# A change to a kernel

A Trainium2 kernel in raw Bass. Each change is traced through the code before it is run; then its result is given, and at the end why.

## The inputs

From the reference program:

~~~python
kernel_name = 'mk_macaron_d1_jaxref_r8_cc437e'
_drawn_inputs = setup_inputs
def setup_inputs(seed: int=0):
    np.random.seed(seed)
    _w = jnp.asarray
    def _L0_attn_setup():
        import jax, jax.numpy as jnp
        import numpy as np
        B, S, HID, NH, BS = (1, 256, 128, 16, 64)
        D = HID // NH
        THRESH = 0.01
        SCALE = D ** (-0.5)
        key = jax.random.key(seed)
        ks = jax.random.split(key, 5)
        wscale = 1.0 / np.sqrt(HID)
        x = jax.random.normal(ks[0], (B, S, HID), dtype=jnp.float32)
        wq = jax.random.normal(ks[1], (HID, HID), dtype=jnp.float32) * wscale
        wk = jax.random.normal(ks[2], (HID, HID), dtype=jnp.float32) * wscale
        wv = jax.random.normal(ks[3], (HID, HID), dtype=jnp.float32) * wscale
        wo = jax.random.normal(ks[4], (HID, HID), dtype=jnp.float32) * wscale
        return {'x': x, 'wq': wq, 'wk': wk, 'wv': wv, 'wo': wo}
    _L0_attn_in = _L0_attn_setup()
    def _L0_ffn_setup():
        import jax, jax.numpy as jnp
        import numpy as np
        TOPK = 4
        key = jax.random.key(seed)
        ks = jax.random.split(key, 9)
        B, T, D = (4, 256, 128)
        E, H = (32, 128)
        HS = H * TOPK
        s = lambda k, shape, fan: jax.random.normal(k, shape, dtype=jnp.float32) / np.sqrt(fan)
        return {'x': jax.random.normal(ks[0], (B, T, D), dtype=jnp.float32), 'router_w': s(ks[1], (E, D), D), 'router_bias': jnp.zeros((E,), dtype=jnp.float32), 'gate_w': s(ks[2], (E, H, D), D), 'up_w': s(ks[3], (E, H, D), D), 'down_w': s(ks[4], (E, D, H), H), 'sgate_w': s(ks[5], (HS, D), D), 'sup_w': s(ks[6], (HS, D), D), 'sdown_w': s(ks[7], (D, HS), HS)}
    _L0_ffn_in = _L0_ffn_setup()
    _d = {'L0_attn_x': _L0_attn_in['x'], 'L0_attn_wq': _L0_attn_in['wq'], 'L0_attn_wk': _L0_attn_in['wk'], 'L0_attn_wv': _L0_attn_in['wv'], 'L0_attn_wo': _L0_attn_in['wo'], 'L0_ffn_router_w': _L0_ffn_in['router_w'], 'L0_ffn_router_bias': _L0_ffn_in['router_bias'], 'L0_ffn_gate_w': _L0_ffn_in['gate_w'], 'L0_ffn_up_w': _L0_ffn_in['up_w'], 'L0_ffn_down_w': _L0_ffn_in['down_w'], 'L0_ffn_sgate_w': _L0_ffn_in['sgate_w'], 'L0_ffn_sup_w': _L0_ffn_in['sup_w'], 'L0_ffn_sdown_w': _L0_ffn_in['sdown_w']}
    _x0 = _d['L0_attn_x']
    _d['L0_attn_x'] = jax.random.normal(jax.random.fold_in(jax.random.key(seed), 1), (8, 512, 128), dtype=_x0.dtype)
    del _x0
    return _d
def setup_inputs(seed=0):
    import zlib
    import numpy as np
    out = dict(_drawn_inputs(seed))
    spreads = {'L0_ffn_router_bias': (0.0, 0.1)}
    factors = {}
    for name, (base, spread) in spreads.items():
        noise = np.random.default_rng([zlib.crc32(name.encode()), seed]).standard_normal(out[name].shape)
        drawn = base * np.exp(spread * noise) if base else spread * noise
        out[name] = jnp.asarray(drawn.astype(out[name].dtype))
    for name, factor in factors.items():
        out[name] = (out[name] * factor).astype(out[name].dtype)
    return out
~~~

## The kernel

This version passes the check below. Parts that the changes do not touch are left out, as marked.

~~~python
import concourse.bass as bass
from concourse import mybir
from contextlib import ExitStack
FP32 = mybir.dt.float32
BF16 = mybir.dt.bfloat16
U32 = mybir.dt.uint32
I32 = mybir.dt.int32
ALU = mybir.AluOpType
ACT = mybir.ActivationFunctionType
AX = mybir.AxisListType.X
P = 128
D = 128
NH, HD = 16, 8
BS = 64
# ... lines 15 to 18 left out
E, K, H, HS = 32, 4, 128, 512
# ... lines 20 to 27 left out
    def link(self, ins):
        self.mark(ins)
        self.engine.wait_ge(self.sem, self.n + self.off)
# ... lines 31 to 38 left out
        self.index, self.slot, self.round = k + 2 * i, k % 2, k // 2 + i
    def plus(self, d):
        return Batch(self.k + d, self.i)
def build(nc, x, wqkv, wo, rw, rb, wgu, wd, sg, su, sd, out):
    T = x.shape[0]
    NB = T // 4
    CH = 2
    CT = T // CH
    TG = CT // 4
    BLK = (CT * P * K + E * (P - 1)) // P
    BLK += -BLK % 8
    GR = BLK // 4
    ctx = ExitStack()
    with ctx:
# ... lines 53 to 58 left out
        qk_parts = [nc.dram_tensor(f"qk_parts{s}", [6, NH * HD, 512], BF16).ap() for s in range(2)]
        mask_rows = [nc.dram_tensor(f"mask_rows{s}", [NH * 8, 512], BF16).ap() for s in range(2)]
        max_rows = [nc.dram_tensor(f"max_rows{s}", [3 * NH, 512], BF16).ap() for s in range(2)]
        X = sb("X", [P, T, D])
        wqkv_s = sb("wqkv_s", [P, 3 * D])
# ... lines 64 to 66 left out
        wgu_s = sb("wgu_s", [P, E * 2 * H])
        wd_s = sb("wd_s", [P, E * D])
# ... lines 69 to 72 left out
        identb = sb("identb", [P, P], BF16)
# ... lines 74 to 81 left out
        eps_c = sb("eps_c", [P, 1])
# ... lines 83 to 98 left out
        O = [arena_o[:, 4608 * s:4608 * (s + 1)].rearrange("p (h i j c) -> p h i j c", h=NH, i=4, j=8)
# ... lines 100 to 114 left out
        mv = sb("mv", [P, CT, 2])
        rstd = sb("rstd", [P, CT])
# ... lines 117 to 139 left out
        ids = [sb(f"ids{c}", [1, GR], I32) for c in range(CH)]
        XG = [sb("XG0", [P, 512])[:, :], beside_xn.take(512)]
        XG = [g.rearrange("p (b d) -> p b d", b=4) for g in XG]
        XT = [sb("XT0", [P, 512]), beside_xn.take(512)]
# ... lines 144 to 146 left out
        HT = [sb(f"HT{s}", [P, 512]) for s in range(2)]
        YG = [sb(f"YG{s}", [P, 4, D]) for s in range(2)]
        SHT = [work_g.take(2048).rearrange("p (j n) -> p j n", j=4) for s in range(2)]
        xa = XG[0]
        xaT = XT[0]
        qk_hi, qk_mid, qk_lo = ([in_g.take(256, BF16) for n in range(2)] for _ in range(3))
        rest = [HT[0], HT[1]]
        bsum = sb("bsum", [P, 2, 8])
        kmd = in_g.take(128).rearrange("p (h j) -> p h j", h=NH)
        mbt = in_g.take(256, BF16)
# ... lines 157 to 159 left out
        tmp = in_n.take(512).rearrange("p (i h j) -> p i h j", i=4, h=NH)
# ... lines 161 to 173 left out
        AO = YG[1][:, :, :].rearrange("p i (h d) -> p i h d", h=NH)
# ... lines 175 to 178 left out
        def bank(n):
            return banks[:, n, :]
# ... lines 181 to 210 left out
        e_tx = sem("e_tx")
# ... lines 212 to 218 left out
        e_yc = sem("e_yc")
        e_st = [sem(f"e_st{s}") for s in range(2)]
# ... lines 221 to 224 left out
        a_stat = sem("a_stat")
        a_sqrt = sem("a_sqrt")
        a_xa = sem("a_xa")
        a_tx = sem("a_tx")
        a_xt = sem("a_xt")
        a_qk = sem("a_qk")
        a_hi = sem("a_hi")
        a_rest = sem("a_rest")
        a_sum = sem("a_sum")
        a_parts = sem("a_parts")
        a_nat = sem("a_nat")
        a_natc = sem("a_natc")
# ... lines 237 to 241 left out
        a_mnc = sem("a_mnc")
        a_dw = sem("a_dw")
        a_stk = [sem(f"a_stk{s}") for s in range(2)]
        a_a = sem("a_a")
        a_ar = sem("a_ar")
        a_mp = sem("a_mp")
        a_mt = sem("a_mt")
        a_mtc = sem("a_mtc")
# ... lines 250 to 263 left out
        t_kr = sem("t_kr")
        t_w = sem("t_w")
        t_ao = sem("t_ao")
# ... lines 267 to 269 left out
        t_x = sem("t_x")
# ... lines 271 to 279 left out
        def _(sp):
            for c in range(CH):
                sp.dma_start(X[:, c * CT:(c + 1) * CT, :], x[c * CT:(c + 1) * CT].rearrange("t p d -> p t d")).then_inc(s_x[c], 16)
            for dst, src in ((rw_s, rw), (rb_s, rb.rearrange("(a e) -> a e", a=1).to_broadcast([P, E])),
                             (sg_s, sg), (su_s, su), (wqkv_s, wqkv), (wo_s, wo)):
                sp.dma_start(dst[:, :], src).then_inc(s_w, 16)
            sp.dma_start(sd_s[:, :, :], sd).then_inc(s_w, 16)
            sp.wait_ge(s_zt, 1)
            for c in range(CH):
                for n in range(BLK // 16):
                    sp.dma_start(XS[c][n * 16 * P:(n + 1) * 16 * P, :].rearrange("(b p) d -> p b d", p=P),
                                 zero_t.rearrange("p (b d) -> p b d", d=D)).then_inc(s_zero, 16)
            sp.dma_start(wgu_s[:, :], wgu).then_inc(s_we, 16)
            sp.dma_start(wd_s[:, :], wd).then_inc(s_we, 16)
            def load_group(c, q, g, s):
                src = XS[c][bass.ds(g * 512, 512), :].rearrange("(b p) d -> p b d", p=P)
                sp.dma_start(XG[s][:, :, :], src).then_inc(e_xg[s], 16)
            def store_group(c, q, g, s):
                sp.wait_ge(e_yc, q * GR + g + 1)
                dst = YS[c][bass.ds(g * 512, 512), :].rearrange("(b p) d -> p b d", p=P)
                sp.dma_start(dst, YG[s][:, :, :]).then_inc(e_st[s], 16)
            def ffn(f):
                for c in range(CH):
                    q = CH * f + c
                    sp.wait_ge(e_scat[c], (f + 1) * CT * K * 16)
                    for s in range(2):
# ... lines 306 to 319 stand in the diff
                for par in range(2):
                    dst = KS[s][64 * par + 48:64 * par + 56, :].rearrange("p (a n) -> p a n", n=512)
                    sp.dma_start(dst, key_block[:, :].unsqueeze(1).to_broadcast([8, 8, 512])).then_inc(a_cdma, 16)
                    dst = KS[s][64 * par + 56:64 * par + 59, :].rearrange("p (a n) -> p a n", n=512)
# ... lines 324 to 329 stand in the diff
                    sp.wait_ge(a_mw, 16 * (a.index + 1))
                    for par in range(2):
                        src = max_rows[a.slot].rearrange("(m h) n -> m h n", m=3)[:, par::2, :]
# ... lines 333 to 342 stand in the diff
                    if "B" in what:
                        sp.wait_ge(a_pv, NH * (b.index + 1))
                    for n, (stack, terms) in enumerate(((QS, (0, 0, 0, 1, 1, 2)), (KS, (0, 1, 2, 0, 1, 0)))):
                        for par in range(2):
                            for row, m in enumerate(terms):
                                src = qk_parts[c.slot][3 * n + m].rearrange("(h d) n -> d h n", d=HD)[:, par::2, :]
                                p0 = 64 * par + HD * row
                                dst = stack[c.slot][p0:p0 + HD, :].rearrange("p (a n) -> p a n", n=512)
                                sp.dma_start(dst, src).then_inc(a_stk[c.slot], 16)
                    for par in range(2):
                        src = mask_rows[c.slot].rearrange("(h j) n -> j h n", j=8)[:, par::2, :]
                        dst = QS[c.slot][64 * par + 48:64 * par + 56, :].rearrange("p (a n) -> p a n", n=512)
                        sp.dma_start(dst, src).then_inc(a_stk[c.slot], 16)
# ... lines 356 to 363 left out
            sp.wait_ge(a_pv, NH * NB)
            sp.dma_start(wgu_s[:, :], wgu).then_inc(s_we, 16)
            sp.dma_start(wd_s[:, :], wd).then_inc(s_we, 16)
            ffn(1)
            for c in range(CH):
                sp.wait_ge(e_comb, (CH + c + 1) * CT)
                sp.dma_start(out[c * CT:(c + 1) * CT].rearrange("t p d -> p t d"),
                             X[:, c * CT:(c + 1) * CT, :]).then_inc(s_out, 16)
            sp.wait_ge(s_out, 16 * CH)
        @block.gpsimd
        def _(pool):
# ... lines 375 to 415 left out
            for half in range(2):
                part = diag_sel[64 * half:64 * half + 64, :, :]
                ch.link(g.affine_select(out=part, in_=part, compare_op=ALU.not_equal, fill=1.0, base=-half,
                                        pattern=[[-2, 4], [1, 8]], channel_multiplier=0))
            g.tensor_scalar(diag_bias[:, :, :], diag_sel[:, :, :], -1.0, BIG, ALU.add, ALU.mult).then_inc(s_cst, 1)
            def scatter(f, c):
# ... lines 422 to 425 left out
                if f:
                    pool.wait_ge(e_tx, CH * GR)
# ... lines 428 to 432 left out
            def gather(f, c, tiles=range(CT)):
                q = CH * f + c
                if 0 in tiles:
                    for s in range(2):
                        pool.wait_ge(e_st[s], 16 * (q + 1) * (GR // 2))
                for t in tiles:
                    for k in range(K):
                        pool.indirect_dma_start(
                            G[c][t][:, k, :], None, YS[c],
                            bass.IndirectOffsetOnAxis(ap=pos[c][:, k, t:t + 1], axis=0)).then_inc(e_gat[c], 16)
# ... lines 443 to 455 left out
            def values(b):
                pool.wait_ge(a_natc, 4 * (b.index + 1))
# ... lines 458 to 463 left out
            def parts(c):
                for n in range(2):
                    pool.wait_ge(a_rest, 2 * c.index + n + 1)
                    if n == 0 and (c.k >= 1):
                        pool.wait_ge(a_dw, 7 * 16 * c.index)
                    pool.nop(nofuse=True)
                    ch.link(g.tensor_copy(qk_mid[n][:, :], rest[n][:, :]))
                    g.tensor_tensor(qk_lo[n][:, :], rest[n][:, :], qk_mid[n][:, :], ALU.subtract).then_inc(a_parts, 1)
            def step(b, what):
                a, c, t = b.plus(1), b.plus(2), b.plus(-1)
                if "T" in what:
                    pool.wait_ge(t_kr, t.index + 1)
                    for i in range(4):
                        o = O[t.slot][:, :, i, :, 0:8]
                        kr = KR[:, i, :, :].unsqueeze(3).to_broadcast([P, NH, 8, HD])
                        g.tensor_tensor(o, o, kr, ALU.mult).then_inc(t_w, 1)
                if "A" in what:
                    if "T" in what:
                        pool.wait_ge(t_ao, t.index + 1)
# ... lines 483 to 503 left out
        def _(act):
            ch = Chain(act, ach)
            def copy(dst, src):
                return nc.scalar.activation(dst, src, ACT.Copy)
            def normalise(f, c):
# ... lines 509 to 512 left out
                nc.scalar.activation(rstd[:, :], mv[:, :, 1], ACT.Sqrt, bias=eps_c[:, :]).then_inc(f_sqrt, 1)
                for n in range(TG):
                    act.wait_ge(f_tx, q * TG + n + 1)
                    copy(XNT[:, (c * TG + n) * 512:(c * TG + n + 1) * 512], bank(4 + n % 2)).then_inc(f_xnt, 1)
# ... lines 517 to 527 left out
            def experts(f, c):
                q = CH * f + c
                def xt(g, s):
                    act.wait_ge(e_tx, q * GR + g + 1)
                    copy(XT[s][:, :], bank(4)).then_inc(e_xt, 1)
                def silu(g, s):
                    act.wait_ge(e_gu, q * GR + g + 1)
                    v = banks[:, 2 * s:2 * s + 2, :].rearrange("p a (b c) -> p (a b) c", c=256)
                    o = SG[s][:, :].rearrange("p (b c) -> p b c", b=4)
                    nc.scalar.activation(o, v[:, :, 0:128], ACT.Silu).then_inc(e_s, 1)
                def y(g, s):
# ... lines 539 to 562 stand in the diff
                copy(AOT[:, :], bank(6)).then_inc(t_atc, 1)
            def probs(b, h, n):
                for j in range(AH):
# ... lines 566 to 570 left out
            def take_ot(b, h, n):
# ... lines 572 to 574 left out
                copy(OT, bank(5)).then_inc(a_otc, 1)
            def take_o(b, h, n):
                act.wait_ge(a_ot, n + h + 1)
                o = O[b.slot][:, h, :, :, :].rearrange("p i (j a) c -> p (i j) (a c)", a=2)
                copy(o, bank(4).rearrange("p (m c) -> p m c", c=32)[:, :, 0:18]).then_inc(a_oc, 1)
            def step(b, what):
# ... lines 581 to 584 left out
                for h in range(NH + 2):
                    if "B" in what:
                        if h >= 2:
                            take_ot(b, h - 2, n)
                        if h < NH:
# ... lines 590 to 598 stand in the diff
                        mx = MX[a.slot].rearrange("p i h j -> p (i h j)")
# ... lines 600 to 624 stand in the diff
            experts(0, 0)
            experts(0, 1)
            for rounds, _, part in steps():
                if rounds is None:
                    for k, what in part:
                        step(Batch(k), what)
                else:
                    with act.Fori(0, rounds) as i:
                        for k, what in part:
# ... lines 634 to 640 left out
        def _(dve):
# ... lines 642 to 663 left out
            def route(f, c):
# ... lines 665 to 677 left out
                v.tensor_tensor(L, L, top8[:, :, 0:1].to_broadcast([P, CT, E]), ALU.subtract).then_inc(f_lm, 1)
# ... lines 679 to 712 left out
                v.tensor_scalar(eblk[:, :], eblk[:, :], float(E - 1), None, ALU.min).then_inc(f_eb, 1)
                ch.link(v.tensor_scalar(begin[:, :], begin[:, :], float(P), None, ALU.mult))
                yield
                v.tensor_tensor(place, bank(5), scan, ALU.add).then_inc(dch, 1)
# ... lines 717 to 729 left out
                v.tensor_copy(ids[c][:, :], bank(4)[0:1, 0:GR]).then_inc(f_ids, 1)
                yield
            def shared(f):
                base = CH * TG * f
                pieces = (None for c in range(CH) for _ in route(f, c))
                def finish(g):
                    dve.wait_ge(h_y, base + g + 1)
                    xg = X[:, 4 * g:4 * g + 4, :].rearrange("p t d -> p (t d)")
                    v.scalar_tensor_tensor(xg, bank(6), 0.5, xg, ALU.mult, ALU.add).then_inc(h_x, 1)
# ... lines 739 to 749 left out
            def experts(f, c):
                q = CH * f + c
                def mul(g, s):
                    dve.wait_ge(e_s, q * GR + g + 1)
                    u = banks[:, 2 * s:2 * s + 2, :].rearrange("p a (b c) -> p (a b) c", c=256)
                    v.tensor_tensor(HG[s][:, :, :], SG[s][:, :].rearrange("p (b c) -> p b c", b=4), u[:, :, 128:256],
                                    ALU.mult).then_inc(e_h, 1)
# ... lines 757 to 767 stand in the diff
                for t0 in range(0, CT, 4):
                    for k in range(K):
                        for t in range(t0, t0 + 4):
                            xt = X[:, c * CT + t, :]
                            last = v.scalar_tensor_tensor(xt, G[c][t][:, k, :], GW[c][:, t, k:k + 1], xt, ALU.mult, ALU.add)
# ... lines 773 to 777 left out
            def tail1(t):
# ... lines 779 to 786 left out
                v.tensor_tensor(MX[s], MX[s], rinv[:, :, :].unsqueeze(3).to_broadcast(BJ), ALU.mult).then_inc(t_pm, 1)
            def tail2(t):
                dve.wait_ge(t_pt, t.index + 1)
                ch.link(v.tensor_reduce(bmax[:, :], bank(6).rearrange("p (b n) -> p b n", n=BS), AX, ALU.max))
                v.tensor_scalar(keepx[:, :].rearrange("p (b n) -> p b n", n=BS),
                                bmax[:, :].unsqueeze(2).to_broadcast([P, 8, BS]), THRESH, None, ALU.is_gt).then_inc(t_kx, 1)
            def tail3(t):
                s = t.slot
                dve.wait_ge(t_kn, t.index + 1)
                v.tensor_tensor(KR, bank(7).rearrange("p (i h j) -> p i h j", i=4, h=NH),
                                rinv[:, :, :].unsqueeze(3).to_broadcast(BJ), ALU.mult).then_inc(t_kr, 1)
                dve.wait_ge(t_kr, t.index + 1)
                ch.link(v.tensor_tensor(tmp, KR, AL[s], ALU.mult))
                ch.link(v.tensor_tensor(tmp, tmp, diag_sel[:, :, :].unsqueeze(2).to_broadcast(BJ), ALU.mult))
                ch.link(v.tensor_reduce(dcor[:, :, :], tmp, AX, ALU.add))
                ch.link(v.tensor_tensor(dcor[:, :, :], rinv[:, :, :], dcor[:, :, :], ALU.subtract))
                ch.link(v.tensor_tensor(dcor[:, :, :], dcor[:, :, :], ediag[s][:, :, :], ALU.mult))
                for half in range(2):
                    ps = slice(64 * half, 64 * half + 64)
# ... lines 806 to 818 stand in the diff
                v.tensor_tensor(xg, xg, bank(7), ALU.add).then_inc(t_x, 1)
            def maxima(a, h):
                for i in range(4):
                    n = 4 * h + i
                    dve.wait_ge(a_a, 4 * NH * a.index + n + 1)
                    v.tensor_reduce(MX[a.slot][:, i, h, :], bank(n % 2).rearrange("p (b n) -> p b n", n=BS), AX,
                                    ALU.max).then_inc(a_ar, 1)
            def rows(a):
                s = a.slot
                dve.wait_ge(a_mnc, a.index + 1)
                dve.wait_ge(a_ar, 4 * NH * (a.index + 1))
                v.tensor_tensor(tmp, diag_bias[:, :, :].unsqueeze(2).to_broadcast(BJ),
                                sdiag[s][:, :, :].unsqueeze(3).to_broadcast(BJ), ALU.add)
                v.tensor_scalar(AL[s], MN[s], -1.0, None, ALU.is_ge)
                ch.link(v.tensor_tensor(MX[s], MX[s], MN[s], ALU.add))
                ch.link(v.tensor_tensor(MX[s], MX[s], tmp, ALU.max))
                ch.link(v.tensor_reduce(mrow[:, :, :], MX[s], AX, ALU.max))
                v.tensor_scalar(mparts[:, :, 0, :], mrow[:, :, :], -1.0, None, ALU.mult)
                v.tensor_tensor(ediag[s][:, :, :], sdiag[s][:, :, :], mrow[:, :, :], ALU.subtract)
                ch.link(v.tensor_tensor(MX[s], MX[s], mrow[:, :, :].unsqueeze(3).to_broadcast(BJ), ALU.subtract))
                ch.link(v.scalar_tensor_tensor(mres[:, :, :], mrow[:, :, :], -1.0, mparts[:, :, 0, :],
                                               ALU.mult, ALU.subtract))
                ch.link(v.tensor_copy(mparts[:, :, 1, :], mres[:, :, :]))
# ... lines 842 to 849 stand in the diff
                dve.nop(nofuse=True)
                for j in range(4):
                    last = v.bn_aggr(mv[:, j, :], stats[:, j, :])
                last.then_inc(a_stat, 1)
                dve.wait_ge(a_sqrt, c.index + 1)
                ch.link(v.reciprocal(rstd[:, 0:4], rstd[:, 0:4]))
                for j in range(4):
# ... lines 857 to 868 stand in the diff
                v.tensor_tensor(kmd[:, :, :], block_diag[:, :, :], bsum[:, 1:2, :].to_broadcast([P, NH, 8]),
                                ALU.mult).then_inc(a_kmd, 1)
                dve.wait_ge(a_natc, 4 * (c.index + 1))
                for i in range(4):
                    last = v.tensor_tensor(prod[:, i, :, :], NAT[:, i, 0, :, :], NAT[:, i, 1, :, :], ALU.mult)
                ch.link(last)
                v.tensor_reduce(sdiag[s][:, :, :], prod, AX, ALU.add).then_inc(a_sd, 1)
                dve.wait_ge(a_mb, c.index + 1)
# ... lines 877 to 904 stand in the diff
            normalise(0, 0)
            normalise(0, 1)
# ... lines 907 to 912 left out
            for rounds, _, part in steps():
                if rounds is None:
# ... lines 915 to 925 left out
            dve.wait_ge(t_x, NB)
# ... lines 927 to 932 left out
            combine(1, 1)
        @block.tensor
# ... lines 935 to 940 stand in the diff
                    pe.wait_ge(s_cst, 1)
                    pe.wait_ge(s_w, 7 * 16)
                if f == 1 and c == 0:
                    pe.wait_ge(t_x, NB)
# ... lines 945 to 973 left out
            def block_experts(f, c):
                pe.wait_ge(f_eb, CH * f + c + 1)
                mm(bank(4)[0:1, 0:GR], eblk[:, :], pack[:, :], start=True, stop=True).then_inc(f_ebt, 1)
            def shared(f):
                base = CH * TG * f
                def gate_up(g, j):
                    n = 4 * (base + g) + j
                    xn = XNT[:, g * 512:(g + 1) * 512]
                    if n >= 2:
                        pe.wait_ge(h_m, n - 1)
                    mm(bank(j % 2), sg_s[:, j * P:(j + 1) * P], xn, start=True, stop=True)
                    mm(bank(2 + j % 2), su_s[:, j * P:(j + 1) * P], xn, start=True, stop=True).then_inc(h_g, 1)
                    m = 4 * g + j
                    if m % PIECES == 4 and m // PIECES < CH:
                        counts(f, m // PIECES)
                    if m % PIECES == 8 and m // PIECES < CH:
                        block_experts(f, m // PIECES)
                def down(g):
                    pe.wait_ge(h_m, 4 * (base + g + 1))
                    if g:
                        pe.wait_ge(h_x, base + g)
                    for t in range(4):
                        for j in range(4):
                            last = mm(bank(6)[:, t * P:(t + 1) * P], SHT[g % 2][:, j, t * P:(t + 1) * P],
                                      sd_s[:, j, :], start=j == 0, stop=j == 3)
                    last.then_inc(h_y, 1)
                for g in range(CH * TG):
                    gate_up(g, 0)
                    gate_up(g, 1)
                    if g:
                        down(g - 1)
                    gate_up(g, 2)
                    gate_up(g, 3)
                down(CH * TG - 1)
            def experts(f, c):
                q = CH * f + c
                if c == 0:
                    pe.wait_ge(s_we, 32 * (f + 1))
# ... lines 1012 to 1071 stand in the diff
                    m = MX[t.slot][:, i, :, :].rearrange("p h j -> p (h j)")
                    last = tr(bank(6)[:, i * P:(i + 1) * P], m, identf[:, :])
                last.then_inc(t_pt, 1)
            def tail_k(t):
                pe.wait_ge(t_kx, t.index + 1)
                for i in range(4):
                    last = mm(bank(7)[:, i * P:(i + 1) * P], keepx[:, i * P:(i + 1) * P], identb[:, :], start=True, stop=True)
                last.then_inc(t_kn, 1)
            def tail_a(t):
                pe.wait_ge(t_ao, t.index + 1)
# ... lines 1082 to 1085 left out
            def tail_o(t):
# ... lines 1087 to 1090 left out
            def max_scores(a, n):
# ... lines 1092 to 1094 left out
                if a.k >= 1 or n >= 2:
                    pe.wait_ge(a_ar, 4 * NH * a.index + n - 1)
# ... lines 1097 to 1121 left out
            def max_turn(a):
                pe.wait_ge(a_mp, a.index + 1)
                pe.nop(nofuse=True)
                for i in range(4):
# ... lines 1126 to 1154 stand in the diff
                if "B" in what:
                    pe.wait_ge(a_mr[b.slot], 32 * (b.round + 1))
                    pe.wait_ge(a_va, b.index + 1)
                for h in range(NH + 2):
# ... lines 1159 to 1164 stand in the diff
                        if B and h < NH and m < AH:
                            scores(b, h, m)
                        if A and m < AH:
                            max_scores(a, 8 * (h - 4) + 2 * m)
                        if B and 1 <= h <= NH and m >= 1:
                            sums(b, h - 1, m - 1)
                        if B and h >= 2 and m == AH - 1:
                            turn_sums(b, h - 2)
# ... lines 1173 to 1185 stand in the diff
            experts(0, 0)
            experts(0, 1)
            pe.wait_ge(e_yc, CH * GR)
            for rounds, _, part in steps():
                if rounds is None:
                    for k, what in part:
                        step(Batch(k), what)
                else:
                    with pe.Fori(0, rounds) as i:
# ... lines 1195 to 1229 left out
~~~

## The check

Each version is built for the chip and then run in the instruction-level simulator with its race detector on. The run must end, and the outputs must be finite and agree with the reference within bounds. A version can fail by a data race, a semaphore race, a deadlock, NaN or inf, wrong values, a read of memory that it has not written, or a refusal by the build. The simulator fills memory that was never written with NaN and refuses most reads of bytes that still belong to an earlier tile.

## Change 1, to the kernel above

~~~diff
--- before.py
+++ after.py
@@ -306,14 +306,19 @@
                         if q:
                             sp.wait_ge(e_tx, q * GR)
                         load_group(c, q, s, s)
-                    with sp.Fori(0, GR // 2 - 1) as i:
+                    def reload(i, s):
+                        sp.wait_ge(e_tx, q * GR + 2 * i + s + 1)
+                        load_group(c, q, 2 * i + s + 2, s)
+                    for s in range(2):
+                        reload(0, s)
+                    with sp.Fori(1, GR // 2 - 1) as i:
                         for s in range(2):
-                            sp.wait_ge(e_tx, q * GR + 2 * i + s + 1)
-                            load_group(c, q, 2 * i + s + 2, s)
+                            reload(i, s)
+                        for s in range(2):
+                            store_group(c, q, 2 * i - 2 + s, s)
+                    for i in (GR // 2 - 2, GR // 2 - 1):
                         for s in range(2):
                             store_group(c, q, 2 * i + s, s)
-                    for s in range(2):
-                        store_group(c, q, GR - 2 + s, s)
             ffn(0)
             sp.wait_ge(e_yc, CH * GR)
             for s in range(2):
@@ -324,6 +329,11 @@
                     sp.dma_start(dst, ones_b[0:3, :].unsqueeze(1).to_broadcast([3, 8, 512])).then_inc(a_cdma, 16)
             def step(b, what):
                 c, a = b.plus(2), b.plus(1)
+                if "P" in what:
+                    sp.wait_ge(a_parts, 2 * (c.index + 1))
+                    for n in range(2):
+                        for m, part in enumerate((qk_hi[n], qk_mid[n], qk_lo[n])):
+                            sp.dma_start(qk_parts[c.slot][3 * n + m], part[:, :]).then_inc(a_dw, 16)
                 if "A" in what:
                     sp.wait_ge(a_mtc, a.index + 1)
                     sp.dma_start(max_rows[a.slot], mrows[:, :]).then_inc(a_mw, 16)
@@ -333,10 +343,6 @@
                         dst = QS[a.slot][64 * par + 56:64 * par + 59, :].rearrange("p (a n) -> p a n", n=512)
                         sp.dma_start(dst, src).then_inc(a_mr[a.slot], 16)
                 if "P" in what:
-                    sp.wait_ge(a_parts, 2 * (c.index + 1))
-                    for n in range(2):
-                        for m, part in enumerate((qk_hi[n], qk_mid[n], qk_lo[n])):
-                            sp.dma_start(qk_parts[c.slot][3 * n + m], part[:, :]).then_inc(a_dw, 16)
                     sp.wait_ge(a_mbt, c.index + 1)
                     sp.dma_start(mask_rows[c.slot], mbt[:, :]).then_inc(a_dw, 16)
                     sp.wait_ge(a_dw, 7 * 16 * (c.index + 1))
@@ -539,24 +545,26 @@
                     act.wait_ge(e_y, q * GR + g + 1)
                     yg = YG[s][:, :, :].rearrange("p b d -> p (b d)")
                     copy(yg, bank(6 + s)).then_inc(e_yc, 1)
-                def pair(i):
-                    silu(2 * i, 0)
-                    silu(2 * i + 1, 1)
-                    xt(2 * i + 2, 0)
-                    xt(2 * i + 3, 1)
+                def store_buffer(i, s):
+                    if q or not isinstance(i, int) or i >= 1:
+                        act.wait_ge(e_st[s], 16 * (q * (GR // 2) + i))
+                def pair(i, first_pair=False, last_pair=False):
                     for s in range(2):
-                        if q or not (isinstance(i, int) and i == 0):
-                            act.wait_ge(e_st[s], 16 * (q * (GR // 2) + i))
-                        y(2 * i + s, s)
+                        silu(2 * i + s, s)
+                        if not last_pair:
+                            xt(2 * i + 2 + s, s)
+                        if not first_pair:
+                            store_buffer(i - 1, s)
+                            y(2 * i - 2 + s, s)
                 xt(0, 0)
                 xt(1, 1)
-                pair(0)
-                with act.Fori(1, GR // 2 - 1) as i:
+                pair(0, first_pair=True)
+                pair(1)
+                with act.Fori(2, GR // 2 - 1) as i:
                     pair(i)
-                silu(GR - 2, 0)
-                silu(GR - 1, 1)
+                pair(GR // 2 - 1, last_pair=True)
                 for s in range(2):
-                    act.wait_ge(e_st[s], 16 * ((q + 1) * (GR // 2) - 1))
+                    store_buffer(GR // 2 - 1, s)
                     y(GR - 2 + s, s)
             def tail_copy(t):
                 act.wait_ge(t_at, t.index + 1)
@@ -590,9 +598,21 @@
                             probs(b, h, n)
                         if h >= 2:
                             take_o(b, h - 2, n)
-                    if h == 9 and "T" in what:
+                    if h == 0 and "P" in what:
+                        act.wait_ge(a_stat, c.index + 1)
+                        nc.scalar.activation(rstd[:, 0:4], mv[:, 0:4, 1], ACT.Sqrt, bias=eps_c[:, :]).then_inc(a_sqrt, 1)
+                    if h == 8 and "P" in what:
+                        act.wait_ge(a_tx, c.index + 1)
+                        copy(xaT[:, :], bank(7)).then_inc(a_xt, 1)
+                    if h == 10 and "T" in what:
                         tail_copy(t)
-                    if h == 13 and "A" in what:
+                    if h == 13 and "P" in what:
+                        for m in range(2):
+                            act.wait_ge(a_qk, 2 * c.index + m + 1)
+                            if m == 0 and c.k >= 1:
+                                act.wait_ge(a_dw, 7 * 16 * c.index)
+                            copy(qk_hi[m][:, :], bank(m)).then_inc(a_hi, 1)
+                    if h == 14 and "A" in what:
                         act.wait_ge(a_mt, a.index + 1)
                         nc.scalar.activation(mrows[:, :], bank(6).bitcast(BF16)[0:3 * NH, 0:512], ACT.Copy).then_inc(a_mtc, 1)
                         act.wait_ge(a_pd, a.index + 1)
@@ -600,25 +620,17 @@
                         nc.scalar.activation(mx, mx, ACT.Exp, scale=SCALE)
                         e = ediag[a.slot][:, :, :]
                         nc.scalar.activation(e, e, ACT.Exp, scale=SCALE).then_inc(a_pe, 1)
-                    if h == 14 and "P" in what:
-                        act.wait_ge(a_stat, c.index + 1)
-                        nc.scalar.activation(rstd[:, 0:4], mv[:, 0:4, 1], ACT.Sqrt, bias=eps_c[:, :]).then_inc(a_sqrt, 1)
-                        act.wait_ge(a_tx, c.index + 1)
-                        copy(xaT[:, :], bank(7)).then_inc(a_xt, 1)
-                        for m in range(2):
-                            act.wait_ge(a_qk, 2 * c.index + m + 1)
-                            if m == 0 and c.k >= 1:
-                                act.wait_ge(a_dw, 7 * 16 * c.index)
-                            copy(qk_hi[m][:, :], bank(6 + m)).then_inc(a_hi, 1)
-                        for i in range(4):
+                    if h in (15, 16) and "P" in what:
+                        for i in (2 * h - 30, 2 * h - 29):
                             act.wait_ge(a_nat, 4 * c.index + i + 1)
                             if i == 0 and c.k >= 1:
                                 act.wait_ge(a_va, c.index)
                             nat = NAT[:, i, :, :, :].rearrange("p a h d -> p (a h d)")
-                            copy(nat, bank(6 + i % 2)[:, 0:384]).then_inc(a_natc, 1)
+                            copy(nat, bank(i % 2)[:, 0:384]).then_inc(a_natc, 1)
+                    if h == 17 and "P" in what:
                         act.wait_ge(a_mn, c.index + 1)
                         mn = MN[c.slot].rearrange("p i h j -> p (i h j)")
-                        copy(mn, bank(7)).then_inc(a_mnc, 1)
+                        copy(mn, bank(1)).then_inc(a_mnc, 1)
             normalise(0, 0)
             normalise(0, 1)
             shared(0)
@@ -757,11 +769,15 @@
                 def ht(g, s):
                     dve.wait_ge(e_th, q * GR + g + 1)
                     v.tensor_copy(HT[s][:, :], bank(5)).then_inc(e_ht, 1)
-                with dve.Fori(0, GR // 2) as i:
+                mul(0, 0)
+                mul(1, 1)
+                ht(0, 0)
+                with dve.Fori(1, GR // 2) as i:
+                    ht(2 * i - 1, 1)
                     mul(2 * i, 0)
+                    ht(2 * i, 0)
                     mul(2 * i + 1, 1)
-                    ht(2 * i, 0)
-                    ht(2 * i + 1, 1)
+                ht(GR - 1, 1)
             def combine(f, c):
                 q = CH * f + c
                 dve.wait_ge(e_gat[c], (f + 1) * CT * K * 16)
@@ -806,13 +822,13 @@
                     last = v.tensor_tensor(tmp[ps, :, :, :], VA[s][ps, :, :, 9 * half:9 * half + 8],
                                            dcor[ps, :, :].unsqueeze(3).to_broadcast([64, 4, NH, HD]), ALU.mult)
                 ch.mark(last)
-            def tail4(t):
-                for i in range(4):
-                    dve.wait_ge(t_w, 4 * t.index + i + 1)
-                    last = v.tensor_reduce(AO[:, i, :, :], O[t.slot][:, :, i, :, 0:8].rearrange("p h j d -> p h d j"),
-                                           AX, ALU.add)
-                ch.link(last)
-                v.tensor_tensor(AO, AO, tmp, ALU.add).then_inc(t_ao, 1)
+            def tail4(t, i):
+                dve.wait_ge(t_w, 4 * t.index + i + 1)
+                last = v.tensor_reduce(AO[:, i, :, :], O[t.slot][:, :, i, :, 0:8].rearrange("p h j d -> p h d j"),
+                                       AX, ALU.add)
+                if i == 3:
+                    ch.link(last)
+                    v.tensor_tensor(AO, AO, tmp, ALU.add).then_inc(t_ao, 1)
             def tail5(t):
                 dve.wait_ge(t_op, t.index + 1)
                 xg = X[:, bass.ds(4 * t.index, 4), :].rearrange("p t d -> p (t d)")
@@ -842,8 +858,7 @@
                 v.tensor_tensor(mparts[:, :, 2, :], mres[:, :, :], mparts[:, :, 1, :], ALU.subtract).then_inc(a_mp, 1)
                 ch.link(v.tensor_tensor(tmp, AL[s], diag_sel[:, :, :].unsqueeze(2).to_broadcast(BJ), ALU.mult))
                 v.tensor_reduce(adiag[s][:, :, :], tmp, AX, ALU.add).then_inc(a_pd, 1)
-            def prepare(c):
-                s = c.slot
+            def normalise_rows(c):
                 for j in range(4):
                     last = v.bn_stats(stats[:, j, :], X[:, bass.ds(4 * c.index + j, 1), :].rearrange("p a d -> p (a d)"))
                 ch.link(last)
@@ -857,12 +872,14 @@
                     last = v.tensor_scalar(xa[:, j, :], X[:, bass.ds(4 * c.index + j, 1), :].rearrange("p a d -> p (a d)"),
                                            mv[:, j, 0:1], rstd[:, j:j + 1], ALU.subtract, ALU.mult)
                 last.then_inc(a_xa, 1)
+            def prepare(c):
+                s = c.slot
                 for m in range(2):
                     dve.wait_ge(a_hi, 2 * c.index + m + 1)
                     if c.k >= 1 and m == 0:
                         dve.wait_ge(a_parts, 2 * c.index)
-                    v.tensor_tensor(rest[m][:, :], bank(6 + m), qk_hi[m][:, :], ALU.subtract).then_inc(a_rest, 1)
-                    v.tensor_reduce(bsum[:, m, :], bank(6 + m).rearrange("p (b n) -> p b n", n=BS), AX,
+                    v.tensor_tensor(rest[m][:, :], bank(m), qk_hi[m][:, :], ALU.subtract).then_inc(a_rest, 1)
+                    v.tensor_reduce(bsum[:, m, :], bank(m).rearrange("p (b n) -> p b n", n=BS), AX,
                                     ALU.add).then_inc(a_sum, 1)
                 dve.wait_ge(a_sum, 2 * (c.index + 1))
                 ch.link(v.tensor_scalar(bsum[:, :, :], bsum[:, :, :], 1.0 / BS, None, ALU.mult))
@@ -877,28 +894,27 @@
                 if c.k >= 1:
                     dve.wait_ge(a_dw, 7 * 16 * c.index)
                 v.tensor_scalar(mbt[:, :].rearrange("p (b n) -> p b n", n=BS),
-                                bank(6)[:, 0:8].unsqueeze(2).to_broadcast([P, 8, BS]),
+                                bank(0)[:, 0:8].unsqueeze(2).to_broadcast([P, 8, BS]),
                                 THRESH * float(HD) ** 0.5, -BIG, ALU.is_le, ALU.mult).then_inc(a_mbt, 1)
                 dve.wait_ge(a_sd, c.index + 1)
             def step(b, what):
                 a, c, t = b.plus(1), b.plus(2), b.plus(-1)
                 if "T" in what:
                     tail1(t)
+                if "P" in what:
+                    normalise_rows(c)
+                if "T" in what:
                     tail2(t)
                     tail3(t)
+                for h in range(NH):
+                    if "A" in what:
+                        maxima(a, h)
+                    if "T" in what:
+                        if h in (3, 5, 7, 9):
+                            tail4(t, (h - 3) // 2)
+                        if h == 13:
+                            tail5(t)
                 if "A" in what:
-                    for h in range(4):
-                        maxima(a, h)
-                if "T" in what:
-                    tail4(t)
-                if "A" in what:
-                    for h in range(4, 12):
-                        maxima(a, h)
-                if "T" in what:
-                    tail5(t)
-                if "A" in what:
-                    for h in range(12, NH):
-                        maxima(a, h)
                     rows(a)
                 if "P" in what:
                     prepare(c)
@@ -935,6 +951,7 @@
         def _(pe):
             mm, tr = nc.tensor.matmul, nc.tensor.transpose
             packed = [pe.alloc_register(f"packed{s}") for s in range(2)]
+            packed_before = [pe.alloc_register(f"packed_before{s}") for s in range(2)]
             def normalise(f, c):
                 q = CH * f + c
                 if q == 0:
@@ -1012,60 +1029,74 @@
                     pe.wait_ge(f_ids, CH * (f + 1))
                 if c == 0:
                     pe.wait_ge(h_x, CH * TG * (f + 1))
+                def first(g):
+                    return q == 0 and isinstance(g, int) and g == 0
                 def rows(g, i, s):
                     pe.wait_ge(e_xg[s], 16 * (q * (GR // 2) + i + 1))
-                    if q or not (isinstance(g, int) and g == 0):
+                    if not first(g):
                         pe.wait_ge(e_xt, q * GR + g)
                     for j in range(4):
                         last = tr(bank(4)[:, j * P:(j + 1) * P], XG[s][:, j, :], identf[:, :])
                     last.then_inc(e_tx, 1)
-                def gate_up(g, s, which):
+                def gate_up(g, s, four):
                     pe.wait_ge(e_xt, q * GR + g + 1)
                     for j in range(4):
                         o = bank(2 * s + j // 2)[:, 256 * (j % 2):256 * (j % 2) + 256]
-                        last = mm(o, XT[s][:, j * P:(j + 1) * P], wgu_s[:, bass.ds(which[j] * (2 * H), 2 * H)],
+                        which = (four >> (5 * j)) & (E - 1)
+                        last = mm(o, XT[s][:, j * P:(j + 1) * P], wgu_s[:, bass.ds(which * (2 * H), 2 * H)],
                                   start=True, stop=True)
                     last.then_inc(e_gu, 1)
                 def turn(g, s):
                     pe.wait_ge(e_h, q * GR + g + 1)
-                    if q or not (isinstance(g, int) and g == 0):
+                    if not first(g):
                         pe.wait_ge(e_ht, q * GR + g)
                     for j in range(4):
                         last = tr(bank(5)[:, j * P:(j + 1) * P], HG[s][:, j, :], identf[:, :])
                     last.then_inc(e_th, 1)
-                def down(g, i, s, which):
+                def down(g, s, four):
                     pe.wait_ge(e_ht, q * GR + g + 1)
+                    if q or not isinstance(g, int) or g >= 2:
+                        pe.wait_ge(e_yc, q * GR + g - 1)
                     for j in range(4):
+                        which = (four >> (5 * j)) & (E - 1)
                         last = mm(bank(6 + s)[:, j * P:(j + 1) * P], HT[s][:, j * P:(j + 1) * P],
-                                  wd_s[:, bass.ds(which[j] * D, D)], start=True, stop=True)
+                                  wd_s[:, bass.ds(which * D, D)], start=True, stop=True)
                     last.then_inc(e_y, 1)
-                def fetch(i):
+                def fetch(regs, i):
                     for s in range(2):
-                        pe.reg_load(packed[s], ids[c][0:1, bass.ds(2 * i + s, 1)])
-                def pair(i, more):
-                    four = [pe.snap(packed[s], min_val=0, max_val=E ** 4 - 1) for s in range(2)]
-                    which = [(four[s] >> (5 * j)) & (E - 1) for s in range(2) for j in range(4)]
-                    if q or not (isinstance(i, int) and i == 0):
-                        pe.wait_ge(e_yc, q * GR + 2 * i)
-                    gate_up(2 * i, 0, which[0:4])
-                    gate_up(2 * i + 1, 1, which[4:8])
-                    if more:
-                        fetch(i + 1)
+                        pe.reg_load(regs[s], ids[c][0:1, bass.ds(2 * i + s, 1)])
+                def pair(i, first_pair=False, last_pair=False):
+                    four, before = ([pe.snap(r, min_val=0, max_val=E ** 4 - 1) for r in regs]
+                                    for regs in (packed, packed_before))
+                    gate_up(2 * i, 0, four[0])
+                    if not last_pair:
+                        fetch(packed, i + 1)
+                        fetch(packed_before, i)
+                    if not first_pair:
+                        turn(2 * i - 1, 1)
+                    if not last_pair:
+                        rows(2 * i + 2, i + 1, 0)
+                    if not first_pair:
+                        down(2 * i - 2, 0, before[0])
+                    gate_up(2 * i + 1, 1, four[1])
                     turn(2 * i, 0)
-                    if more:
-                        rows(2 * i + 2, i + 1, 0)
-                    turn(2 * i + 1, 1)
-                    if more:
+                    if not last_pair:
                         rows(2 * i + 3, i + 1, 1)
-                    down(2 * i, i, 0, which[0:4])
-                    down(2 * i + 1, i, 1, which[4:8])
-                fetch(0)
+                    if not first_pair:
+                        down(2 * i - 1, 1, before[1])
+                    return four
+                fetch(packed, 0)
+                fetch(packed_before, 0)
                 rows(0, 0, 0)
                 rows(1, 0, 1)
-                pair(0, True)
-                with pe.Fori(1, GR // 2 - 1) as i:
-                    pair(i, True)
-                pair(GR // 2 - 1, False)
+                pair(0, first_pair=True)
+                pair(1)
+                with pe.Fori(2, GR // 2 - 1) as i:
+                    pair(i)
+                four = pair(GR // 2 - 1, last_pair=True)
+                turn(GR - 1, 1)
+                down(GR - 2, 0, four[0])
+                down(GR - 1, 1, four[1])
             def tail_p(t):
                 pe.wait_ge(t_pm, t.index + 1)
                 for i in range(4):
@@ -1126,29 +1157,34 @@
                     m = mparts[:, i, :, :].rearrange("p m h -> p (m h)")
                     last = tr(bank(6).bitcast(BF16)[0:3 * NH, i * P:(i + 1) * P], m, identb[:, :])
                 last.then_inc(a_mt, 1)
-            def prepare(c, after_max):
+            def turn_rows(c, t):
                 pe.wait_ge(a_xa, c.index + 1)
+                if t is not None:
+                    pe.wait_ge(t_kr, t.index + 1)
                 for j in range(4):
                     last = tr(bank(7)[:, j * P:(j + 1) * P], xa[:, j, :], identf[:, :])
                 last.then_inc(a_tx, 1)
+            def project(c, a):
                 pe.wait_ge(a_xt, c.index + 1)
-                if after_max is not None:
-                    pe.wait_ge(a_mtc, after_max.index + 1)
                 for m in range(2):
-                    mm(bank(6 + m), wqkv_s[:, m * D:(m + 1) * D], xaT[:, :], start=True, stop=True).then_inc(a_qk, 1)
-                for i in range(4):
-                    if i < 2:
-                        pe.wait_ge(a_sum, 2 * c.index + i + 1)
-                    else:
-                        pe.wait_ge(a_natc, 4 * c.index + i - 1)
-                    mm(bank(6 + i % 2)[:, 0:384], xaT[:, i * P:(i + 1) * P], wqkv_s[:, :], start=True, stop=True).then_inc(a_nat, 1)
+                    if a is not None:
+                        pe.wait_ge(a_ar, 4 * NH * (a.index + 1) - 1 + m)
+                    mm(bank(m), wqkv_s[:, m * D:(m + 1) * D], xaT[:, :], start=True, stop=True).then_inc(a_qk, 1)
+            def project_rows(c, i):
+                if i < 2:
+                    pe.wait_ge(a_sum, 2 * c.index + i + 1)
+                else:
+                    pe.wait_ge(a_natc, 4 * c.index + i - 1)
+                mm(bank(i % 2)[:, 0:384], xaT[:, i * P:(i + 1) * P], wqkv_s[:, :], start=True, stop=True).then_inc(a_nat, 1)
+            def block_scores(c):
                 pe.wait_ge(a_natc, 4 * (c.index + 1))
                 pe.wait_ge(a_kmd, c.index + 1)
-                mm(bank(6)[:, 0:8], kmd[:, :, :].rearrange("p h j -> p (h j)"), bsum[:, 0, :], start=True,
+                mm(bank(0)[:, 0:8], kmd[:, :, :].rearrange("p h j -> p (h j)"), bsum[:, 0, :], start=True,
                    stop=True).then_inc(a_mb, 1)
+            def turn_mask(c):
                 pe.wait_ge(a_mbt, c.index + 1)
                 for i in range(4):
-                    last = mm(bank(7)[:, i * P:(i + 1) * P], mbt[:, i * P:(i + 1) * P], identb[:, :], start=True, stop=True)
+                    last = mm(bank(1)[:, i * P:(i + 1) * P], mbt[:, i * P:(i + 1) * P], identb[:, :], start=True, stop=True)
                 last.then_inc(a_mn, 1)
             def step(b, what):
                 a, c, t = b.plus(1), b.plus(2), b.plus(-1)
@@ -1159,6 +1195,7 @@
                     B, A = "B" in what, "A" in what and 4 <= h < 12
                     if A and h == 4:
                         pe.wait_ge(a_stk[a.slot], STK * (a.round + 1))
+                        pe.wait_ge(a_mnc, a.index + 1)
                         if a.k == 0:
                             pe.wait_ge(a_cdma, 8 * 16)
                     for m in range(AH + 1):
@@ -1173,13 +1210,21 @@
                         if A and m < AH:
                             max_scores(a, 8 * (h - 4) + 2 * m + 1)
                     if "T" in what:
-                        {2: tail_p, 3: tail_k, 7: tail_a, 9: tail_o}.get(h, lambda t: None)(t)
-                    if h == 13 and "A" in what:
+                        {1: tail_p, 2: tail_k, 10: tail_a, 11: tail_o}.get(h, lambda t: None)(t)
+                    if "P" in what:
+                        if h == 8:
+                            turn_rows(c, t if "T" in what else None)
+                        if h == 13:
+                            project(c, a if "A" in what else None)
+                        if h in (15, 16):
+                            project_rows(c, 2 * h - 30)
+                            project_rows(c, 2 * h - 29)
+                        if h == 16:
+                            block_scores(c)
+                        if h == 17:
+                            turn_mask(c)
+                    if h == 14 and "A" in what:
                         max_turn(a)
-                    if h == 14 and "P" in what:
-                        if "T" in what:
-                            pe.wait_ge(t_x, t.index + 1)
-                        prepare(c, a if "A" in what else None)
             normalise(0, 0)
             normalise(0, 1)
             shared(0)
~~~

### Trace

1. The hunks in order.
   - SP `ffn`: loads run two pairs ahead of stores. It touches XG, YG, e_tx, e_xg, e_yc, e_st.
   - SP `step`: the `qk_parts` writes move ahead of the a_mtc wait.
   - ACT `experts`: y lags silu by a pair. It touches banks 0-4, 6, 7.
   - ACT `step`: sqrt goes to h 0, xaT to h 8, tail_copy to h 10, qk_hi to h 13, exps to h 14, NAT to h 15/16, MN to h 17. The projection reads move from banks 6/7 to 0/1.
   - DVE `experts`: mul and ht are reordered.
   - DVE `tail4`: it is split by i.
   - DVE `prepare`: it is split, and banks 6/7 become 0/1.
   - DVE `step`: tail4 goes after h 3, 5, 7, 9, and tail5 after h 13.
   - PE `experts`: software pipeline with a second register pair.
   - PE `prepare`: it is split over h 8, 13, 15, 16, 17. Tail hooks become 1, 2, 10, 11, max_turn goes to h 14, and an a_mnc wait is added at h 4.

2. Sizes: T = 8*512/128 = 32, NB = 8, CT = 16. BLK = (8192+4064)//128 = 95, rounded to 96, so GR = 24 and there are 12 pairs.
   SP loads groups 0 and 1, `reload(0, s)` loads 2 and 3, and the loop i = 1..10 loads 4..23. Stores are pairs 0..9 in the loop, then 10 and 11. Each group is moved once.

3. Can the expert pipeline stall? In pair 5, PE runs gate_up(10), turn(9), rows(12), down(8), gate_up(11), turn(10), rows(13), down(9).
   SP has `reload(5, s)` waiting for e_tx of groups 10 and 11, which pair 4 issued, and it precedes the store of pair 4. ACT's y(8) waits for the store of pair 3, made in SP's i = 4. ACT runs silu(10), xt(12), y(8), silu(11), xt(13), y(9). DVE runs ht(9), mul(10), ht(10), mul(11). All follow PE's order, so no cycle appears.

4. Are expert buffers overwritten early?
   - Banks 0/1: gate_up(10) follows turn(8), which waited for e_h of mul(8).
   - HT[0]: ht(10) needs turn(10), issued after down(8).
   - XT[0]: xt(12) needs rows(12), after gate_up(10).
   - HG[1]: mul(11) follows ht(9), which needed turn(9).
   - Bank 6: down(8) has `pe.wait_ge(e_yc, q * GR + g - 1)`, 7 copies in this chunk, so y(6) is done.
   - YG: `store_buffer` waits for the earlier store.

   These close.

5. Are the expert numbers right after early fetches? `four` is snapped before `fetch(packed, i + 1)`, and a snap yields a value. `fetch(packed_before, i)` gives pair i+1 the numbers of pair i, which down(2(i+1)-2) needs. The last two downs use the returned `four`. In pair(0), `before` is unused. This closes.

6. Banks 0/1 for the projection: `project` waits for a_ar of 64*(a+1)-1+m. For m = 0, 63 reductions cover n = 62, the last on bank 0. For m = 1, 64 cover n = 63.
   Bank 1's mask is copied out under a_mnc, awaited at the next h 4. Bank 0's mask is read under a_mbt, awaited by `turn_mask`. The printed lines order both.

7. Bank 7: turn_rows at h 8 waits for t_kr, so KR has been read out. tail_o at h 11 should follow ACT's tail_copy (h 10), which comes after the xaT copy at h 8. The body of tail_o is left out, but it can only consume AOT, which tail_copy makes. Bank 6's max_turn at h 14 is behind tail_a and its copy in the same way.

8. SP's moved wait: a_parts needs a_rest. That needs a_hi from ACT h 13, which needs PE `project` at h 13. None of these needs a_mtc at h 14, and DVE reaches `prepare` after `rows(a)`, which needs only a_mnc and a_ar. No cycle here.

9. The start of a step with T, A and P. DVE tail1 raises t_pm, then normalise_rows raises a_stat and waits for a_sqrt. ACT gives that after probs at h 0, fed by PE h 0. PE h 1 issues tail_p, DVE tail2 raises t_kx, PE h 2 issues tail_k, and DVE tail3 ends. This moves forward.

10. Now the pacing of maxima against the tail. PE calls `max_scores(a, 8 * (h - 4) + 2 * m)` and the +1 form for h = 4..11. `rows(a)` needs 64 reductions, so each h must give eight and AH is 4:
    - h 8 gives n = 32..39.
    - h 10 gives n = 48..55.
    - h 11 gives n = 56..63.

    Each n waits by `pe.wait_ge(a_ar, 4 * NH * a.index + n - 1)`, so n-1 reductions of this batch must be done. DVE `maxima(a, h)` takes `n = 4 * h + i`.

11. tail4: DVE's i = 3 part follows maxima(9), n up to 39, which PE issued in h 8. DVE then raises t_ao once the pool's t_w is there. PE h 10 needs at most 54 reductions for n = 55. DVE gives them in maxima(13), with no tail wait between h 9 and the end of 13. tail_a at h 10 therefore runs, ACT copies AOT, and PE enters h 11.

12. tail5: does DVE meet t_op in time? After maxima(13) DVE has reduced n = 0..55, count 56, and runs `if h == 13: tail5(t)`, whose first line is `dve.wait_ge(t_op, t.index + 1)`. The producer is the output projection, tail_o, since tail5 adds bank 7 and the projection needs the AOT that tail_a leads to. Its hook is `11: tail_o`, placed after the whole `for m in range(AH + 1)` loop of that h.

13. PE in h 11:
    - n = 56 waits for 55, met.
    - n = 57 waits for 56, met by n = 55.
    - n = 58 (m = 1) waits for 57, which needs the reduction of n = 56. That is the first of maxima(14), behind tail5 on DVE.

    PE cannot reach tail_o, so t_op is not raised, and DVE cannot reach maxima(14), so a_ar stays at 56. The Trainium skill's VectorE/ScalarE pages describe strict FIFO queues, and its TensorE page lets only LDWEIGHTS be pulled ahead while matmuls stay in program order. Neither engine can get past its wait.

14. Could the old placement show a miscount? Before, tail5 followed maxima(11), count 48, and tail_o was hooked after h 9, whose last n = 47 needs 46 reductions. That fits, so the reading of the loops agrees with the passing version. The new pair, tail5 after 56 reductions and tail_o after n = 63 (needing 62), does not.

15. Is the combination reached? With NB = 8 batches and tail t = b-1 beside a = b+1, the steady steps carry both T and A. Earlier steps lack T, so they do not meet it.

16. Forecast: the expert stage and the first attention steps should run. The first step holding both T and A should then stop, with PE waiting for a_ar of 57 within the batch and DVE waiting for t_op. The cycle is fixed by program order and does not depend on timing. No earlier race was found in the printed lines; the left-out ones leave a small doubt. A deadlock is expected.

Verdict before the run: it deadlocks (chance of passing: 3 in 100).

### Result

The version deadlocked.

~~~text
DeadlockException: Deadlock detected!
simulate(): machine quiescent with 8 timeline(s) still parked — deadlock:
  Core 0: PE waits for DVE, DVE waits for PE.
  The program has branches, so an instruction said to be still to come may never run.
  Core 0: PE is stuck at I-16661 (Matmult, kernel.py:1128): a_ar (Sem171) is 184 and must be >= 185. DVE I-8745 (TensorReduce, kernel.py:840) adds 1 on each pass of its loop, and DVE is stuck in that loop at I-24560; 255 more instructions would add to it.
  Core 0: DVE is stuck at I-24560 (FusedRegOps, just before kernel.py:835): t_op (Sem195) is 0 and must be >= 1. PE I-16827 (Matmult, kernel.py:1120) would add 1, but comes 34 instructions after I-16661, where PE is stuck; 5 more instructions would add to it.
  Core 0: ACT is stuck at I-4289 (Activation, kernel.py:577): a_s (Sem180) is 110 and must be >= 111. PE I-14738 (Matmult, kernel.py:1136) adds 1 on each pass of its loop, and PE is stuck in that loop at I-16661; 319 more instructions would add to it.
  Core 0: PL is stuck at I-24138 (FusedRegOps, just before kernel.py:476): a_rest (Sem156) is 6 and must be >= 7. DVE I-9516 (TensorTensor, kernel.py:881) would add 1, but comes 43 instructions after I-24560, where DVE is stuck; 5 more instructions would add to it.
  Core 0: SP is stuck at I-388 (DMACopy, kernel.py:336): a_parts (Sem158) is 6 and must be >= 8. PL I-1716 (TensorTensor, kernel.py:477) would add 1, but comes 4 instructions after I-2
~~~

## Trying a fix

Step 13 found it. Batch a has index 2: PE's a_ar 184 is 128 + 56 and 185 is 128 + 57; DVE's t_op is 0, needing 1. Since n = 63 needs 62 reductions before tail_o, tail5 must follow maxima(15); h 14 gives only 60.

~~~diff
--- before.py
+++ after.py
@@ -913,5 +913,5 @@
                         if h in (3, 5, 7, 9):
                             tail4(t, (h - 3) // 2)
-                        if h == 13:
+                        if h == 15:
                             tail5(t)
                 if "A" in what:
~~~

All 64 reductions now precede the wait for t_op, so PE can finish h 11 and issue tail_o, and project's a_ar waits at h 13 are met as well. tail5 still precedes rows(a), the next write of bank 7 by tail_k, and max_turn. The remaining risk is a fault the stall hid: banks 0, 1 and 7 in later steps, or the second expert stage with its left-out lines. Chance of passing: 84 in 100.

The patched version passed the check.

The run confirms that the stall is gone and showed no later fault; the patched version was not run on a chip. The patch cures the cycle by giving up the place of `tail5` ahead of the last two `maxima` calls. "tail5 must follow maxima(15)" holds only for a place between whole `maxima` calls, since the 62nd reduction comes at i = 1 inside `maxima(15)`. It also holds only with the hook `11: tail_o` kept: issuing `tail_o` right after `tail_a` at h 10, where n = 55 needs 54 reductions, looks like another place, untested.

## Why change 1 failed

The rule comes from the code: a consumer placed among the maxima must leave enough reductions before it for PE to reach its producer. Before the change, `tail5` followed 48 reductions, while `tail_o` after h 9 needed only 46.

A chip would hang too (not run): the Trainium skill's PSUM page makes VectorE's queue strict FIFO, and TensorE's matmuls start in program order.

The trace in hindsight. The forecast was right, and steps 12 and 13 decided it. Step 13 misplaces one source: the strict FIFO of the VectorE and ScalarE queues is stated on the TensorE and PSUM pages.

Step 7 rested on the left-out body of `tail_o`, and step 12 inferred that it raises `t_op`; the message's pending Matmult supports a PE producer. Step 15 rested on the left-out `steps()`. The result settles that a step with T and A is reached.

The pass of the patched version supports steps 3 to 9 within the simulator, including the expert pipeline, banks 0/1 and SP's moved wait, since the patch changes none of them. No run tested those hunks alone.

To carry over. When a change to a two-engine interleave moves a producer on one engine, its consumer's wait on the other, or both, count the increments each side has given at its place after the change: here the reductions before `tail5` must reach what PE needs for the last score issued before `tail_o`.
